# A change to a kernel

A Trainium2 kernel in raw Bass. Each change is traced through the code before it is run; then its result is given, and at the end why.

## The inputs

From the reference program:

~~~python
kernel_name = 'mk_adj_seq_d1_adj_512_18ca49'
_drawn_inputs = setup_inputs
def setup_inputs(seed: int = 0):
    np.random.seed(seed)
    _w = jnp.asarray
    def _rec_inputs():
        import jax
        import jax.numpy as jnp
        _gk = jax.random.key(seed)
        x = -0.0005207 + 1.001 * jax.random.normal(jax.random.fold_in(_gk, 1), (8192, 512), jnp.float32)
        _a = jax.random.bernoulli(jax.random.fold_in(_gk, 2), 0.00195312, (8192, 8192))
        adj = _a.astype(jnp.int32)
        return x, adj
    x, adj = _rec_inputs()
    def _L0_gnn_setup():
        import jax, jax.numpy as jnp
        import numpy as np
        N, DIM = (4096, 512)
        F_OUT = DIM // 8
        HID = int(DIM * 2.0)
        ALPHA = 0.2
        MASK_VAL = -9000000000000000.0
        def _layernorm(x, g, b, eps=1e-05):
            mu = x.mean(-1, keepdims=True)
            var = ((x - mu) ** 2).mean(-1, keepdims=True)
            return (x - mu) * jax.lax.rsqrt(var + eps) * g + b
        key = jax.random.key(seed)
        ks = jax.random.split(key, 8)
        x = jax.random.normal(ks[0], (N, DIM), jnp.float32)
        adj = jax.random.randint(ks[1], (N, N), 0, 2, jnp.int32)
        W = jax.random.normal(ks[2], (DIM, F_OUT), jnp.float32) * 0.1
        a = jax.random.normal(ks[3], (2 * F_OUT, 1), jnp.float32) * 0.1
        fc_w = jax.random.normal(ks[4], (DIM, F_OUT), jnp.float32) * 0.1
        fc_b = jnp.zeros((DIM,), jnp.float32)
        ln1_g = jnp.ones((DIM,), jnp.float32)
        ln1_b = jnp.zeros((DIM,), jnp.float32)
        ln2_g = jnp.ones((DIM,), jnp.float32)
        ln2_b = jnp.zeros((DIM,), jnp.float32)
        fc1_w = jax.random.normal(ks[5], (HID, DIM), jnp.float32) * 0.05
        fc1_b = jnp.zeros((HID,), jnp.float32)
        fc2_w = jax.random.normal(ks[6], (DIM, HID), jnp.float32) * 0.05
        fc2_b = jnp.zeros((DIM,), jnp.float32)
        return dict(x=x, adj=adj, W=W, a=a, fc_w=fc_w, fc_b=fc_b, ln1_g=ln1_g, ln1_b=ln1_b, ln2_g=ln2_g, ln2_b=ln2_b, fc1_w=fc1_w, fc1_b=fc1_b, fc2_w=fc2_w, fc2_b=fc2_b)
    _L0_gnn_all = _L0_gnn_setup()
    _L0_gnn_in = {k: v for k, v in _L0_gnn_all.items() if k in ('W', 'a', 'fc_w', 'fc_b', 'ln1_g', 'ln1_b', 'ln2_g', 'ln2_b', 'fc1_w', 'fc1_b', 'fc2_w', 'fc2_b', )}
    del _L0_gnn_all
    return {
        "x": x,
        "adj": adj,
        "L0_gnn_W": _L0_gnn_in["W"],
        "L0_gnn_a": _L0_gnn_in["a"],
        "L0_gnn_fc_w": _L0_gnn_in["fc_w"],
        "L0_gnn_fc_b": _L0_gnn_in["fc_b"],
        "L0_gnn_ln1_g": _L0_gnn_in["ln1_g"],
        "L0_gnn_ln1_b": _L0_gnn_in["ln1_b"],
        "L0_gnn_ln2_g": _L0_gnn_in["ln2_g"],
        "L0_gnn_ln2_b": _L0_gnn_in["ln2_b"],
        "L0_gnn_fc1_w": _L0_gnn_in["fc1_w"],
        "L0_gnn_fc1_b": _L0_gnn_in["fc1_b"],
        "L0_gnn_fc2_w": _L0_gnn_in["fc2_w"],
        "L0_gnn_fc2_b": _L0_gnn_in["fc2_b"],
    }
def setup_inputs(seed=0):
    import zlib
    import numpy as np
    out = dict(_drawn_inputs(seed))
    spreads = {'L0_gnn_fc_b': (0.0, 0.1),
     'L0_gnn_ln1_g': (1.0, 0.2),
     'L0_gnn_ln1_b': (0.0, 0.1),
     'L0_gnn_ln2_g': (1.0, 0.2),
     'L0_gnn_ln2_b': (0.0, 0.1),
     'L0_gnn_fc1_b': (0.0, 0.1),
     'L0_gnn_fc2_b': (0.0, 0.1)}
    factors = {}
    for name, (base, spread) in spreads.items():
        noise = np.random.default_rng([zlib.crc32(name.encode()), seed]).standard_normal(out[name].shape)
        drawn = base * np.exp(spread * noise) if base else spread * noise
        out[name] = jnp.asarray(drawn.astype(out[name].dtype))
    for name, factor in factors.items():
        out[name] = (out[name] * factor).astype(out[name].dtype)
    return out
~~~

## The kernel

This version passes the check below. Parts that the changes do not touch are left out, as marked.

~~~python
from contextlib import ExitStack
import concourse.bass as bass
from concourse import mybir
F32 = mybir.dt.float32
F32R = mybir.dt.float32r
BF16 = mybir.dt.bfloat16
I32 = mybir.dt.int32
I8 = mybir.dt.int8
U8 = mybir.dt.uint8
U32 = mybir.dt.uint32
FP8 = mybir.dt.float8e4
ALU = mybir.AluOpType
ACT = mybir.ActivationFunctionType
AX_X = mybir.AxisListType.X
RMAX = bass.bass_isa.ReduceOp.max
P = 128
Q = 32
SLOPE = 0.2
EPS = 1e-5
HEADROOM = 48.0
EDGE_BYTE = 0x40
EDGE_WORD = 0x40404040
class Steps:
    def __init__(self, eng, sem, before):
        self.eng, self.sem, self.n = eng, sem, before
    def did(self, ins):
        ins.then_inc(self.sem, 1)
        self.n = self.n + 1
    def wait(self):
        self.eng.wait_ge(self.sem, self.n)
def gat_layer(nc, x, adj, columns, fc_wT, fc_b, fc1_wT, fc2_wT, fc2_b, out):
    N, D = x.shape
    F = fc_wT.shape[0]
    HID = fc1_wT.shape[1]
    KC = D // P
    HC = HID // P
    C1 = F + 1
    PART = 3 * C1
    NB = N // 512
    SUB = 4
    NBL = 16
    STG = 4
    QC = N // 4
    NT = N // P
    RING = 2
    EARLY = 14
    STOCK = 20
    EARLY_AFTER = {6: 0, 14: 1}
    EARLY_BYTES = {7: 0, 15: 1}
    EARLY_TURN = {8: 0, 14: 1}
    EARLY_SIGNS = {11: 0, 12: 1, 13: 2, 14: 3}
    BYTES = 2
    WARM = 40
    CR = 4
    W1_ORDER = (0, 2, 4, 6, 1, 3, 5, 7)
    SPLIT_AT = ((), (), (0,), (2, 4), (6,), (1, 3), (8,), (5, 9), (7, 10), (11,), (12,), (13,), (14,), (15,))
    SPLIT_ORDER = [c for at in SPLIT_AT for c in at]
    def splits(j):
        return SPLIT_AT[j] if 0 <= j < len(SPLIT_AT) else ()
    def act_chunks(n, b):
        return range(1 if n and b in (3, 4, 5) else 2, 4)
    EV = 14
    assert D == 512 and F == 64 and HID == 1024 and N == 8192
    s_dram = nc.dram_tensor("f_src_rows", [1, N], F32).ap()
    with ExitStack() as ctx:
        def sb(name, shape, dt):
            return ctx.enter_context(nc.sbuf_tensor(name, shape, dt))
        def sem(name):
            return ctx.enter_context(nc.semaphore(name))
        with ExitStack() as prep:
            whs = prep.enter_context(nc.sbuf_tensor("whs", [P, NT, F], F32))
            adj_more = prep.enter_context(nc.sbuf_tensor("adj_more", [P, 4, 2048], I32))
            xT = prep.enter_context(nc.sbuf_tensor("xT", [P, 4, 512], F32))
            fcs = prep.enter_context(nc.sbuf_tensor("fcs", [P, D], F32))
        with ExitStack() as staged:
            staged.enter_context(nc.sbuf_tensor("below_staged", [P, 12288], F32))
            adj_last = staged.enter_context(nc.sbuf_tensor("adj_last", [P, 4, 2048], I32))
        with ExitStack() as raw:
            raw.enter_context(nc.sbuf_tensor("below_raw", [P, 8192], F32))
            w2_raw = raw.enter_context(nc.sbuf_tensor("w2_raw", [P, HC, D], F32))
            w1_raw = raw.enter_context(nc.sbuf_tensor("w1_raw", [P, KC, HID], F32))
# ... lines 82 to 122 left out
        acc = ctx.enter_context(nc.psum_tensor("acc", [P, SUB, 512], F32))
        rowp = ctx.enter_context(nc.psum_tensor("rowp", [P, 2, 512], F32))
        turn = ctx.enter_context(nc.psum_tensor("turn", [P, 2, 512], F32))
# ... lines 126 to 132 left out
        def w_of(j):
            return w1_raw[:, j // 2, 512 * (j % 2):512 * (j % 2) + 512] if j < 8 else w2_raw[:, j - 8, :]
# ... lines 135 to 146 left out
        def adj_landed(q):
            if q >= STOCK or EARLY <= q < EARLY + RING:
                return piece_landed[q % RING], 64 * (1 if q < STOCK else (q - STOCK) // RING + 2)
            return early_landed[q if q < EARLY else q - RING], 64
# ... lines 151 to 183 left out
        xT_ready = sem("xT_ready")
        wh_done = sem("wh_done")
        wh_ready = sem("wh_ready")
        table_step = sem("table_step")
        s_stored = sem("s_stored")
# ... lines 189 to 230 left out
        w_low = sem("w_low")
# ... lines 232 to 235 left out
        def _(sp):
            def load_xin(b, u, quarters=(0, 2, 1, 3)):
                for q in quarters:
                    sp.dma_start(xin[u][Q * q:Q * q + Q, :],
                                 x[bass.ds(QC * q + P * b, P), :].rearrange("(p k) d -> p (k d)", k=4))\
                      .then_inc(xin_landed[u], 16)
            def adj_quarters(n, i, qs):
                for q in qs:
                    col = QC * q + 512 * (i // SUB)
                    yield q, adj[bass.ds(n * 512 + (i % SUB) * P, P), col:col + 512].rearrange("(g r) c -> r g c", r=Q)
            def load_piece(n, i, quarters=(0, 1)):
                at = adj_at(16 * n + i)
                for q, rows in adj_quarters(n, i, quarters):
                    sp.dma_start(at[Q * q:Q * q + Q, :].rearrange("r (g c) -> r g c", g=4), rows)\
                      .then_inc(adj_landed(16 * n + i)[0], 16)
            def load_early(q):
                load_piece(q // 16, q % 16, (0, 2, 1, 3))
            def load_srows(n):
                sp.dma_start(srows[:, n % 2, :], s_dram[0:1, bass.ds(n * 512, 512)].to_broadcast([P, 512]))\
                  .then_inc(srow_landed, 16)
            def s_rows_of(q, b0, b1):
                return s_dram[0:1, QC * q + P * b0:QC * q + P * b1].rearrange("a (b p k) -> (a p) b k", p=Q, k=4), \
                    s_tab[Q * q:Q * q + Q, 4 * b0:4 * b1].rearrange("p (b k) -> p b k", k=4)
            def load_w(j):
                src = fc1_wT[P * (j // 2):P * (j // 2) + P, 512 * (j % 2):512 * (j % 2) + 512] if j < 8 \
                    else fc2_wT[P * (j - 8):P * (j - 8) + P, :]
                sp.dma_start(w_of(j), src).then_inc(w_landed[j], 16)
            def load_x(m, p):
                sp.dma_start(xnext[:, :, :],
                             x[bass.ds(m * 512 + p * 256, 256), :].rearrange("(t p) d -> p t d", p=P))\
                  .then_inc(x_landed, 16)
            sp.dma_start(cst[:], columns).then_inc(const_landed, 16)
            for u in range(4):
                load_xin(u, u, (0, 1))
            for i, v in enumerate((fc_b, fc2_b)):
                sp.dma_start(biases[:, i, :], v.to_broadcast([P, D])).then_inc(late_landed, 16)
            for h in range(2):
                sp.dma_start(fcs[F * h:F * h + F, :], fc_wT).then_inc(late_landed, 16)
            for b in range(4, NBL):
                sp.wait_ge(x_turned, 4 * b - 12)
                load_xin(b, b % 4)
                if b in EARLY_AFTER:
                    load_early(EARLY_AFTER[b])
                if b == 8:
                    sp.wait_ge(wh_ready, 4)
                    sp.dma_start(*s_rows_of(0, 0, 4)).then_inc(first_s_stored, 16)
                if b == 10:
                    sp.wait_ge(first_s_stored, 16)
                    load_srows(0)
            for i in range(2, 7):
                load_early(i)
            for i in range(7, 12):
                load_early(i)
            sp.wait_ge(wh_ready, NBL)
            for q in range(4):
                sp.dma_start(*s_rows_of(q, 0 if q else 4, 16)).then_inc(s_stored, 16)
            for i in range(12, EARLY + RING):
                load_early(i)
            sp.wait_ge(s_stored, 64)
            sp.dma_start(snat, s_dram.rearrange("a (t p) -> (a t) p", p=P)).then_inc(s_landed, 16)
            sp.wait_ge(bytes_ready, 8)
            for q in (16, 17):
                load_early(q)
            sp.wait_ge(mask_step, 2)
            load_srows(1)
            sp.wait_ge(bytes_ready, 12)
            for q in (18, 19):
                load_early(q)
            sp.wait_ge(bytes_ready, 14)
            for c in W1_ORDER:
                load_w(c)
            for q in (20, 21):
                sp.wait_ge(bytes_ready, q - 5)
                load_piece(1, q - 16)
            load_x(0, 0)
            def store(m, p):
                sp.dma_start(out[bass.ds(m * 512 + p * 256, 256), :].rearrange("(t p) d -> p t d", p=P),
                             xrows[:, 2 * p:2 * p + 2, :]).then_inc(stored[p], 16)
            def ahead(n, j, last=False):
                if not (last and j >= 8 or 16 * n + j + 8 < STOCK + RING):
                    due = 16 * n + (j + 9 - RING)
                    sp.wait_ge(bytes_ready, due)
                    load_piece(n + (j + 8) // 16, (j + 8) % 16)
                if j == 4 and n and not last:
                    made = 32 * n + 2
                    sp.wait_ge(mask_step, made)
                    load_srows(n + 1)
            for j in range(14, 16):
                ahead(0, j)
            def iteration(n, first=False, last=False):
                for j in range(16):
                    ahead(n, j, last)
                    if first and j < 8:
                        load_w(8 + j)
                    if j == 2 and not first:
                        due = 2 * n - 3
                        sp.wait_ge(out_added, due)
                        store(n - 2, 0)
                    if j == 6:
                        due = 4 * n - 2
                        sp.wait_ge(x1_done, due)
                        load_x(n - 1, 1)
                    if j == 10 and not first:
                        due = 2 * n - 2
                        sp.wait_ge(out_added, due)
                        store(n - 2, 1)
                    if j == 13:
                        due = 4 * n
                        sp.wait_ge(x1_done, due)
                        load_x(n, 0)
# ... lines 346 to 362 left out
        def _(pool):
# ... lines 364 to 369 left out
            def inverse_of(b, s, used):
                pool.wait_ge(stats_done, b + 1)
                if used:
                    pool.wait_ge(wh_ready, b - 1)
                pool.tensor_tensor(rstd[:, s, :], mv[:, s, :, 1], eps[:], ALU.add).then_inc(var_step, 1)
                pool.wait_ge(var_step, b + 1)
                pool.tensor_tensor(rstd[:, s, :], rstd[:, s, :], mhalf[:], ALU.pow).then_inc(rstd_ready, 1)
# ... lines 377 to 383 left out
            def layer_norm(m, p):
                for t in range(2):
                    h = 2 * p + t
                    pool.wait_ge(aggr_done, 4 * m + (h + 1))
                    pool.tensor_tensor(rstd2[:, t:t + 1], mv2[:, t, 1:2], eps[:, 0:1], ALU.add).then_inc(var2_step, 1)
                    pool.wait_ge(var2_step, 4 * m + (h + 1))
                    pool.tensor_tensor(rstd2[:, t:t + 1], rstd2[:, t:t + 1], mhalf[:, 0:1], ALU.pow)\
                        .then_inc(rstd2_ready, 1)
# ... lines 392 to 395 left out
        def _(act):
            def load_xin(b, u):
                for q in (2, 3):
                    act.dma_start(xin[u][Q * q:Q * q + Q, :],
                                  x[bass.ds(QC * q + P * b, P), :].rearrange("(p k) d -> p (k d)", k=4))\
                       .then_inc(xin_landed[u], 16)
            def adj_quarters(n, i, qs):
                for q in qs:
                    col = QC * q + 512 * (i // SUB)
                    yield q, adj[bass.ds(n * 512 + (i % SUB) * P, P), col:col + 512].rearrange("(g r) c -> r g c", r=Q)
            def load_piece(n, i):
                at = adj_at(16 * n + i)
                for q, rows in adj_quarters(n, i, (2, 3)):
                    act.dma_start(at[Q * q:Q * q + Q, :].rearrange("r (g c) -> r g c", g=4), rows)\
                       .then_inc(adj_landed(16 * n + i)[0], 16)
# ... lines 411 to 414 left out
            def move_xT(b, k):
                act.wait_ge(x_turned, 4 * b + (k + 1))
                act.activation(xT[:, k, :], turn[:, k % 2, :], ACT.Copy).then_inc(xT_ready, 1)
            def early_bytes(i, part, parts):
                if not part:
                    act.wait_ge(*adj_landed(i))
                    if i >= BYTES:
                        act.wait_ge(turned, i + 1 - BYTES)
                cols = slice(2048 // parts * part, 2048 // parts * (part + 1))
                done = act.activation(byte_ring[:, i % BYTES, cols].bitcast(I8), adj_at(i)[:, cols], ACT.Sign,
                                      scale=-1.0, bias=0.5)
                if part == parts - 1:
                    done.then_inc(bytes_ready, 1)
            def early_sign(b, k):
                if b == 0 and k == 2:
                    act.wait_ge(srow_landed, 16)
                if k == 2:
                    act.wait_ge(wh_ready, b + 1)
                done = act.activation(sbi[:, b, :, k], srows[:, 0, :], ACT.Sign, bias=d_tab[:, 4 * b + k:4 * b + k + 1])
                if k == 3:
                    done.then_inc(act_signs, 1)
            def piece(b):
                for k in range(4):
                    if b == 0 and k == 3:
                        act.wait_ge(prep_sums, 1)
                    move_xT(b, k)
                    if b in EARLY_BYTES:
                        early_bytes(EARLY_BYTES[b], k, 4)
                    if b in EARLY_SIGNS and k in (1, 3):
                        early_sign(EARLY_SIGNS[b], 2 + k // 2)
# ... lines 445 to 450 left out
            act.activation(u_tab[:, :, 1], d_tab, ACT.Exp, scale=SLOPE, bias=dmax[:, 3:4]).then_inc(exps_done, 1)
            def parts(st, ts=(0, 1)):
                for t in ts:
                    for v in range(2):
                        act.wait_ge(uv_rest, 6 * st + 2 * t + v + 1)
                        c = PART * v + C1 * t
                        act.activation(uv[:, 16 * st:16 * st + 16, c:c + C1], uf[v], ACT.Copy).then_inc(uv_part, 1)
            def load_next(n, i, last=False):
                if not (last and i + RING >= 16):
                    done = 16 * n + (i + 1)
                    act.wait_ge(bytes_ready, done)
                    load_piece(n + (i + RING) // 16, (i + RING) % 16)
            def to_bytes(n, i):
                act.wait_ge(*adj_landed(16 * n + i))
                act.wait_ge(turned, 16 * n + (i + 1 - BYTES))
                act.activation(byte_ring[:, i % BYTES, :].bitcast(I8), adj_at(16 * n + i), ACT.Sign, scale=-1.0, bias=0.5)\
                   .then_inc(bytes_ready, 1)
            def take_signs(n, b):
                if b == 0:
                    act.wait_ge(srow_landed, 16 * n + 16)
                if not (16 * n + b < CR):
                    act.wait_ge(masks_used, 16 * n + (b + 1 - CR))
                for k in act_chunks(n, b):
                    last = act.activation(sbi[:, b % CR, :, k], srows[:, n % 2, :], ACT.Sign,
                                          bias=d_tab[:, 4 * b + k:4 * b + k + 1])
                last.then_inc(act_signs, 1)
# ... lines 477 to 480 left out
            def split_high(j):
                act.wait_ge(w_landed[j], 16)
                if j < 8:
                    act.activation(w1h[:, j // 2, 512 * (j % 2):512 * (j % 2) + 512], w_of(j), ACT.Copy,
                                   scale=lnc[:, 2, j // 2:j // 2 + 1]).then_inc(w_high, 1)
                else:
                    act.activation(w2h[:, j - 8, :], w_of(j), ACT.Copy).then_inc(w_high, 1)
            def move_hT(m, of=turn[:, 1, :]):
                act.wait_ge(h_turned, m + 1)
                act.activation(hT[:], of, ACT.Copy).then_inc(hT_ready, 1)
            def move_h2(m, p, t, of=turn[:, 1, :]):
                act.wait_ge(h2_turned, 4 * m + (2 * p + t + 1))
                act.activation(h2h[:, p, :, P * t:P * t + P], of.rearrange("p (c i) -> p c i", c=KC), ACT.Copy)\
                   .then_inc(h2h_ready, 1)
            def gelu(m, p, h, of=turn[:, 0, :]):
                act.wait_ge(fc1_done, 16 * m + (8 * p + h + 1))
                act.activation(m_f[:, h % 2, :], of[:, 0:256], ACT.Gelu, bias=c1[:, h:h + 1])
                act.activation(m_h[:, h % 2, :], of[:, 0:256], ACT.Gelu, bias=c1[:, h:h + 1])\
                   .then_inc(gelu_done, 1)
            def gelu_of_slot(n, j, halves):
                if j < 8 and halves > 1:
                    gelu(n - 2, 1, j)
                if j >= 8 and halves > 0:
                    gelu(n - 1, 0, j - 8)
            def chain(m, j):
                if j == 4:
                    move_hT(m)
                if j in (7, 8):
                    move_h2(m, 0, j - 7)
                if j in (14, 15):
                    move_h2(m, 1, j - 14)
            def slot(n, j, halves=2, last=False):
                if j >= 1:
                    gelu_of_slot(n, j - 1, halves)
                if halves:
                    chain(n - 1, j)
                if not (last and j >= 13 or n == 0 and j < 1):
                    take_signs(n + (j + 3) // 16, (j + 3) % 16)
                if n == 0 and j in (9, 10):
                    act.wait_ge(bytes_ready, j + 6)
                    load_piece(1, j - 5)
                if not (last and j >= 11 or 16 * n + j + 5 < STOCK):
                    load_next(n + (j + 5) // 16, (j + 5) % 16, last)
                if not (last and j >= 10):
                    to_bytes(n + (j + 6) // 16, (j + 6) % 16)
                if j == 15:
                    gelu_of_slot(n, 15, halves)
            for j in range(16):
                slot(0, j, halves=0)
                if j in (3, 5, 7, 9):
                    parts(2 + j // 6, ((j // 2 + 1) % 2,))
                if j == 10:
                    act.wait_ge(table_step, 9)
                    act.activation(ab_tab[:], ab_tab[:], ACT.Exp).then_inc(exps_done, 1)
                    act.activation(rstd[:, 0, :], mhalf[:], ACT.Gelu)
            for j in range(16):
                slot(1, j, halves=1)
                for c in splits(j):
                    split_high(c)
                if j == 7:
                    act.wait_ge(c1_ready, 1)
            for n in range(2, NB - 1):
                for j in range(16):
                    slot(n, j)
            for j in range(16):
                slot(NB - 1, j, last=True)
            m = NB - 1
            for j in range(8):
                if j == 3:
                    move_hT(m, of=acc[:, 3, :])
                if j >= 6:
                    move_h2(m, 0, j - 6, of=acc[:, 2 + j % 2, :])
# ... lines 553 to 560 left out
        def _(pe):
            def turn_x(b, u, k):
                for c in range(KC):
                    at = 512 * k + P * c
                    mm = pe.transpose(turn[:, k % 2, P * c:P * c + P], xin[u][:, at:at + P], ident[:])
                mm.then_inc(x_turned, 1)
            def weight_sums():
                pe.wait_ge(prep_step, 6)
                for c in range(KC):
                    mm = pe.matmul(rowp[:, 0, 0:66], b1rep[:, c, :], wx[:, c, :], start=(c == 0), stop=(c == KC - 1))
                mm.then_inc(prep_sums, 1)
                pe.wait_ge(prep_step, 11)
                for c in range(KC):
                    mm = pe.matmul(rowp[:, 1, 0:66], ones[:], wx[:, c, :], start=(c == 0), stop=(c == KC - 1))
                mm.then_inc(prep_sums, 1)
            def project_x(b, u, k):
                pe.wait_ge(xT_ready, 4 * b + (k + 1))
                for c in range(KC):
                    mm = pe.matmul(rowp[:, u % 2, 66 * k:66 * k + 66], xT[:, k, P * c:P * c + P], wx[:, c, :],
                                   start=(k == 0 and c == 0), stop=(c == KC - 1), skip_group_check=True)
                if k == 3:
                    mm.then_inc(wh_done, 1)
            def piece(b, u, landed):
                pe.wait_ge(xin_landed[u], landed)
                for k in range(4):
# ... lines 586 to 592 left out
                    if k == 0:
                        pe.wait_ge(wh_ready, b - 1)
            pe.wait_ge(const_made, 2)
            for i in range(WARM):
# ... lines 597 to 613 left out
            project_x(NBL - 1, 3, 3)
            pe.wait_ge(wh_ready, NBL)
            for g in range(8):
                mm = pe.matmul(turn[:, 1, :], ones[:], whs[:, 8 * g:8 * g + 8, :].rearrange("p t f -> p (t f)"),
                               start=(g == 0), stop=(g == 7))
            mm.then_inc(wsum_done, 1)
            def attend(n, b):
                pe.wait_ge(mask_step, 32 * n + (2 * b + 2))
                if n == 0:
                    pe.wait_ge(uv_rest, 6 * (b // 4) + 6)
                for s in range(SUB):
                    if b == 0 and not (n == 0):
                        pe.wait_ge(evac_step, EV * n + (s + 1 - EV))
                    for k in range(4):
                        c = 4 * b + k
                        pe.matmul(acc[:, s, 0:PART], eb[:, (b // 4) % 2, b % 4, P * s:P * s + P, k], uv[:, c, 0:PART],
                                  start=(c == 0), stop=(c == NT - 1), skip_group_check=True)
                        mm = pe.matmul(acc[:, s, PART:2 * PART], sbm[:, b % CR, P * s:P * s + P, k],
                                       uv[:, c, PART:2 * PART], start=False, stop=(c == NT - 1), skip_group_check=True)
                mm.then_inc(masks_used, 1)
            def turn_h(m, to=turn[:, 1, :]):
                pe.wait_ge(evac_step, EV * m + EV)
                if not (m == 0):
                    pe.wait_ge(h2l_ready, 4 * m)
                for s in range(SUB):
                    mm = pe.transpose(to[:, P * s:P * s + P], hcat[:, s, :].bitcast(F32), ident[:])
                mm.then_inc(h_turned, 1)
            def fc(m, p, t, to=turn[:, 1, :]):
                if p == 0 and t == 0:
                    pe.wait_ge(hT_ready, m + 1)
                if p == 1 and t == 0:
                    pe.wait_ge(h2l_ready, 4 * m + 2)
                if t:
                    pe.wait_ge(x1_done, 4 * m + (2 * p + 1))
                rows = hT[:, P * (2 * p + t):P * (2 * p + t) + P]
                pe.matmul(to, rows, fch[:], start=True, stop=False)
                pe.matmul(to, rows, fcl[:], start=False, stop=True).then_inc(fc_done, 1)
            def turn_h2(m, p, t, to=turn[:, 1, :]):
                pe.wait_ge(xhat2_ready, 4 * m + (2 * p + t + 1))
                if t == 0:
                    pe.wait_ge(x1_done, 4 * m + (2 * p + 2))
                else:
                    pe.wait_ge(h2l_ready, 4 * m + (2 * p + 1))
                for c in range(KC):
                    mm = pe.transpose(to[:, P * c:P * c + P], xhat[:, t, P * c:P * c + P], ident[:])
                mm.then_inc(h2_turned, 1)
            def fc1(m, p, h, to=turn[:, 0, :], free=0):
                if h == 0:
                    pe.wait_ge(h2l_ready, 4 * m + (2 * p + 2))
                if not (m == 0 and p == 0 and h == 0):
                    pe.wait_ge(gelu_done, 16 * m + (8 * p + h - free))
                for c in range(KC):
                    w, wl = w1h[:, c, P * h:P * h + P], w1l[:, c, P * h:P * h + P]
                    pe.matmul(to[:, 0:256], w, h2h[:, p, c, :], start=(c == 0), stop=False)
                    pe.matmul(to[:, 0:256], w, h2l[:, p, c, :], start=False, stop=False)
                    mm = pe.matmul(to[:, 0:256], wl, h2h[:, p, c, :], start=False, stop=(c == KC - 1))
                mm.then_inc(fc1_done, 1)
            def fc2(m, p, h):
                pe.wait_ge(m_ready, 16 * m + (8 * p + h + 1))
                if h == 0 and not (m == 0 and p == 0):
                    pe.wait_ge(out_added, 2 * m + p)
                for t in range(2):
                    hi, lo = m_h[:, h % 2, P * t:P * t + P], m_l[:, h % 2, P * t:P * t + P]
                    pe.matmul(rowp[:, t, :], hi, w2h[:, h, :], start=(h == 0), stop=False)
                    pe.matmul(rowp[:, t, :], hi, w2l[:, h, :], start=False, stop=False)
                    mm = pe.matmul(rowp[:, t, :], lo, w2h[:, h, :], start=False, stop=(h == HC - 1))
                if h == HC - 1:
                    mm.then_inc(fc2_done, 1)
            def chain(m, j):
                if j == 3:
                    turn_h(m)
                if j in (4, 5):
                    fc(m, 0, j - 4)
                if j in (6, 7):
                    turn_h2(m, 0, j - 6)
                if j in (11, 12):
                    fc(m, 1, j - 11)
                if j in (13, 14):
                    turn_h2(m, 1, j - 13)
            def slot(n, j, halves=2):
                if j:
                    attend(n, j)
                if halves:
                    chain(n - 1, j)
                if j < 8 and halves > 1:
                    fc1(n - 2, 1, j)
                if j >= 8:
                    fc1(n - 1, 0, j - 8)
                if j == 0 and halves > 1:
                    fc2(n - 2, 0, 7)
                if 1 <= j < 9 and halves > 1:
                    fc2(n - 2, 1, j - 1)
                if j >= 9:
                    fc2(n - 1, 0, j - 9)
                if j == 0:
                    attend(n, j)
            def fc1_bias(j):
                pe.wait_ge(w_landed[j], 16)
                for i in range(4):
                    h = 4 * (j % 2) + i
                    mm = pe.matmul(rowp[:, 0, h:h + 1], w_of(j)[:, P * i:P * i + P], lnc[:, 3, j // 2:j // 2 + 1],
                                   start=(j == 0 and i == 0), stop=(j >= 6), skip_group_check=True)
                mm.then_inc(c1_done, 1)
            for b in range(16):
                if b == 8:
                    pe.wait_ge(s_landed, 16)
                    pe.transpose(turn[:, 0, 0:NT], snat, ident[0:NT, 0:NT]).then_inc(s_turned, 1)
                attend(0, b)
            for j in range(16):
                if j == 8:
                    pe.wait_ge(w_low, SPLIT_ORDER.index(6) + 1)
                if j == 9:
                    pe.wait_ge(c1_ready, 1)
                if j >= 9:
                    pe.wait_ge(w_low, SPLIT_ORDER.index(j - 1) + 1)
                if j < 4:
                    for c in W1_ORDER[2 * j:2 * j + 2]:
                        fc1_bias(c)
                slot(1, j, halves=1)
            pe.wait_ge(w_low, 16)
            for n in range(2, NB):
                for j in range(16):
                    slot(n, j)
            m = NB - 1
            for j in range(8):
                if j == 3:
                    turn_h(m, to=acc[:, 3, :])
# ... lines 741 to 767 left out
        def _(dve):
# ... lines 769 to 801 left out
            def keep_wh(b, u):
                dve.wait_ge(rstd_ready, b + 1)
                dve.wait_ge(wh_done, b + 1)
                got = rowp[:, u % 2, 0:264].rearrange("p (k f) -> p k f", k=4)
                dve.tensor_tensor(wh_scaled[:, u % 2], got, rstd[:, u % 2, :].unsqueeze(2).to_broadcast([P, 4, F + 2]), ALU.mult)\
                   .then_inc(wh_step, 1)
                dve.wait_ge(wh_step, b + 1)
                dve.tensor_tensor(whs[:, bass.ds(4 * b, 4), :], wh_scaled[:, u % 2, :, 0:F],
                                  crow[:, 0:F].unsqueeze(1).to_broadcast([P, 4, F]), ALU.add)
                dve.tensor_tensor(sd_tab[:, :, bass.ds(4 * b, 4)].rearrange("p v t -> p t v"), wh_scaled[:, u % 2, :, F:F + 2],
                                  crow[:, F:F + 2].unsqueeze(1).to_broadcast([P, 4, 2]), ALU.add).then_inc(wh_ready, 1)
            def split_fc():
                dve.wait_ge(late_landed, 16 * 4)
                dve.tensor_copy(fch[:], fcs[:]).then_inc(fc_high, 1)
                dve.wait_ge(fc_high, 1)
                dve.tensor_tensor(fcl[:], fcs[:], fch[:].bitcast(F32), ALU.subtract)
            stats(0, 0, 0)
            stats(1, 0, 1)
            tab = Steps(dve, table_step, 0)
            def uv_rows(st, t):
                if t == 0 and st:
                    dve.wait_ge(uv_rest, 6 * st)
                for v in range(2):
                    us = u_tab[:, 16 * st:16 * st + 16, v:v + 1]
# ... lines 826 to 829 left out
                    else:
                        c = PART * v + C1 * (t - 1)
                        dve.wait_ge(uv_part, 4 * st + 2 * t + v - 1)
                        rest = uf[v] if t == 1 else uv[:, 16 * st:16 * st + 16, c + C1:c + 2 * C1]
                        dve.tensor_tensor(rest, uf[v], uv[:, 16 * st:16 * st + 16, c:c + C1], ALU.subtract)\
                           .then_inc(uv_rest, 1)
            def row_tables():
                dve.wait_ge(s_turned, 1)
                tab.did(dve.tensor_scalar(t_tab, turn[:, 0, 0:NT], dmax[:, 1:2], None, ALU.add))
                tab.wait()
                tab.did(dve.scalar_tensor_tensor(lt_tab, t_tab, SLOPE, t_tab, ALU.mult, ALU.max))
                tab.wait()
                tab.did(dve.tensor_tensor(ab_tab[:, :, 0], t_tab, lt_tab, ALU.subtract))
                tab.did(dve.scalar_tensor_tensor(ab_tab[:, :, 1], t_tab, SLOPE, lt_tab, ALU.mult, ALU.subtract))
                tab.did(dve.tensor_reduce(wsum[:], turn[:, 1, :].rearrange("p (t f) -> p f t", f=F), AX_X, ALU.add))
            def turn_piece(n, i):
                st = i // SUB
                dve.wait_ge(bytes_ready, 16 * n + (i + 1))
                if i % SUB == 0 and not (16 * n + 4 * st < 8):
                    dve.wait_ge(masks_used, 16 * n + (4 * st - 4))
                g = 4 * (i % SUB)
                dst = edges[:, st % 2, :].rearrange("p (b g r) -> p g b r", b=4, r=Q)[:, g:g + 4, :, :]
                dve.transpose(dst, byte_ring[:, i % BYTES, :].bitcast(U32).rearrange("p (g b w) -> p g b w", g=4, b=4))\
                   .then_inc(turned, 1)
            def own_signs(n, b):
                if not (16 * n + b < CR):
                    dve.wait_ge(masks_used, 16 * n + (b + 1 - CR))
                if b == 0:
                    dve.wait_ge(srow_landed, 16 * n + 16)
                for k in range(act_chunks(n, b).start):
                    last = dve.tensor_scalar(sbu[:, b % CR, :, k], srows[:, n % 2, :], nd_tab[:, 4 * b + k:4 * b + k + 1],
                                             float(EDGE_BYTE), ALU.is_lt, ALU.mult)
                last.then_inc(dve_signs, 1)
            def masks(n, b):
                at = 32 * n + 2 * b
                st = b // 4
                e = edges[:, st % 2, 512 * (b % 4):512 * (b % 4) + 512]
                sg = signs[:, b % CR, :]
                if b % 4 == 0:
                    dve.wait_ge(turned, 16 * n + (4 * st + 4))
                dve.wait_ge(act_signs, 16 * n + (b + 1))
                dve.wait_ge(dve_signs, 16 * n + (b + 1))
                dve.scalar_tensor_tensor(sg, e, EDGE_WORD, sg, ALU.bitwise_and, ALU.bitwise_and).then_inc(mask_step, 1)
                dve.wait_ge(mask_step, at + 1)
                dve.scalar_tensor_tensor(e, e, EDGE_WORD, sg, ALU.bitwise_and, ALU.bitwise_xor).then_inc(mask_step, 1)
            def sum_parts(m):
                ev = Steps(dve, evac_step, EV * m)
                dve.wait_ge(masks_used, 16 * m + 16)
                for s in range(SUB):
                    ev.did(dve.tensor_reduce(red[:, s, :, :], accp[:, s, :, :, :], AX_X, ALU.add))
            def attention_rows(m, half):
                ev = Steps(dve, evac_step, EV * m + (SUB + 5 * half))
                none, total, inverse = den[:, 0, :], den[:, 1, :], den[:, 2, :]
                if half:
                    ev.wait()
                    ev.did(dve.tensor_tensor(hp, none.unsqueeze(2).to_broadcast([P, SUB, F]),
                                             wsum[:].unsqueeze(1).to_broadcast([P, SUB, F]), ALU.mult))
                    ev.wait()
                    ev.did(dve.tensor_tensor(num[:, :, 0:F], num[:, :, 0:F], hp, ALU.add))
                    ev.wait()
                    ev.did(dve.tensor_tensor(hp, num[:, :, 0:F], inverse.unsqueeze(2).to_broadcast([P, SUB, F]),
                                             ALU.mult))
                    ev.wait()
                    ev.did(dve.tensor_copy(hcat[:, :, 0:F], hp))
                    ev.wait()
                    ev.did(dve.tensor_tensor(hcat[:, :, F:2 * F], hp, hcat[:, :, 0:F].bitcast(F32), ALU.subtract))
                    return
                ev.wait()
                ab = ab_tab[:, bass.ds(4 * m, 4), :].unsqueeze(3).to_broadcast([P, SUB, 2, C1])
                ev.did(dve.tensor_tensor(red, red, ab, ALU.mult))
                ev.wait()
                ev.did(dve.tensor_tensor(num, red[:, :, 0, :], red[:, :, 1, :], ALU.add))
                ev.wait()
                ev.did(dve.tensor_scalar(none, num[:, :, F], 0.0, None, ALU.is_equal))
                ev.wait()
                ev.did(dve.scalar_tensor_tensor(total, none, float(N), num[:, :, F], ALU.mult, ALU.add))
                ev.wait()
                ev.did(dve.reciprocal(inverse, total))
            def split_low(j):
                dve.wait_ge(w_high, SPLIT_ORDER.index(j) + 1)
                raw = w_of(j)
                if j < 8:
                    dve.wait_ge(c1_done, W1_ORDER.index(j) + 1)
                    cols = slice(512 * (j % 2), 512 * (j % 2) + 512)
                    dve.scalar_tensor_tensor(w1l[:, j // 2, cols], raw, lnc[:, 2, j // 2:j // 2 + 1],
                                             w1h[:, j // 2, cols].bitcast(F32), ALU.mult, ALU.subtract)\
                       .then_inc(w_low, 1)
                else:
                    dve.tensor_tensor(w2l[:, j - 8, :], raw, w2h[:, j - 8, :].bitcast(F32), ALU.subtract)\
                       .then_inc(w_low, 1)
            def bias_x(m, p):
                dve.wait_ge(x_landed, 32 * m + (16 * p + 16))
                dve.tensor_tensor(xnext[:], xnext[:], biases[:, 0:1, :].to_broadcast([P, 2, D]), ALU.add)\
                   .then_inc(x_biased, 1)
            def bias_out(m, p):
                dve.wait_ge(xhat2_ready, 4 * m + (2 * p + 2))
                xr = xrows[:, 2 * p:2 * p + 2, :]
                dve.tensor_tensor(xr, xr, biases[:, 1:2, :].to_broadcast([P, 2, D]), ALU.add).then_inc(out_biased, 1)
            def add_out(m, p):
                dve.wait_ge(out_biased, 2 * m + (p + 1))
                dve.wait_ge(fc2_done, 2 * m + (p + 1))
                xr = xrows[:, 2 * p:2 * p + 2, :]
                dve.tensor_tensor(xr, rowp[:, :, :], xr, ALU.add).then_inc(out_added, 1)
            def add_attention(m, p, t, of=turn[:, 1, :]):
                at = 4 * m + (2 * p + t + 1)
                if t == 0:
                    dve.wait_ge(x_biased, 2 * m + (p + 1))
                    if not (m == 0):
                        dve.wait_ge(stored[p], 16 * m)
                dve.wait_ge(fc_done, at)
                xr = xrows[:, 2 * p + t, :]
                dve.tensor_tensor(xr, of, xnext[:, t, :], ALU.add).then_inc(x1_done, 1)
                dve.wait_ge(x1_done, at)
                dve.bn_stats(stat[:, t, :], xr).then_inc(bn_done, 1)
                dve.wait_ge(bn_done, at)
                dve.bn_aggr(mv2[:, t, :], stat[:, t, :]).then_inc(aggr_done, 1)
            def normalise2(m, p, t):
                dve.wait_ge(rstd2_ready, 4 * m + (2 * p + t + 1))
                dve.tensor_scalar(xhat[:, t, :], xrows[:, 2 * p + t, :], mv2[:, t, 0:1], rstd2[:, t:t + 1],
                                  ALU.subtract, ALU.mult).then_inc(xhat2_ready, 1)
            def low_h2(m, p, t, of=turn[:, 1, :]):
                dve.wait_ge(h2h_ready, 4 * m + (2 * p + t + 1))
                dve.tensor_tensor(h2l[:, p, :, P * t:P * t + P], of.rearrange("p (c i) -> p c i", c=KC),
                                  h2h[:, p, :, P * t:P * t + P].bitcast(F32), ALU.subtract).then_inc(h2l_ready, 1)
            def low_m(m, p, h):
                dve.wait_ge(gelu_done, 16 * m + (8 * p + h + 1))
                dve.tensor_tensor(m_l[:, h % 2, :], m_f[:, h % 2, :], m_h[:, h % 2, :].bitcast(F32), ALU.subtract)\
                   .then_inc(m_ready, 1)
            def slot(n, j, halves=2, last=False):
                m = n - 1
                def turns(*ahead):
                    for i in ahead:
                        if not (last and j + i >= 16):
                            turn_piece(n + (j + i) // 16, (j + i) % 16)
                def low_m_of(j):
                    if j < 8 and halves > 1:
                        low_m(n - 2, 1, j)
                    if j >= 8 and halves > 0:
                        low_m(n - 1, 0, j - 8)
                if j == 0 and halves > 1:
                    low_m(n - 2, 0, 7)
                if j == 1 and halves > 1:
                    add_out(n - 2, 0)
                if j == 9 and halves > 1:
                    add_out(n - 2, 1)
                if not (last and j >= 13 or n == 0 and j < 1):
                    own_signs(n + (j + 3) // 16, (j + 3) % 16)
                if halves:
                    if j in (7, 8):
                        low_h2(m, 0, j - 7)
                    if j in (14, 15):
                        low_h2(m, 1, j - 14)
                if j:
                    low_m_of(j - 1)
                if halves:
                    if j in (5, 6):
                        add_attention(m, 0, j - 5)
                    if j in (12, 13):
                        add_attention(m, 1, j - 12)
                if j % 4 == 0 and not (n == 0 and j == 0):
                    turns(4, 5)
                if j % 4 in (1, 2):
                    turns(5)
                if not (last and j >= 14 or n == 0 and j < 2):
                    masks(n + (j + 2) // 16, (j + 2) % 16)
                if halves:
                    if j < 2:
                        attention_rows(m, j)
                    if j in (5, 6):
                        normalise2(m, 0, j - 5)
                    if j in (12, 13):
                        normalise2(m, 1, j - 12)
                    if j == 3:
                        bias_x(m, 0)
                    if j == 10:
                        bias_x(m, 1)
                    if j == 11:
                        bias_out(m, 0)
                if j == 2 and halves > 1:
                    bias_out(m - 1, 1)
                if j == 15:
                    sum_parts(n)
            for b in range(NBL):
# ... lines 1013 to 1021 left out
                if b == 3:
                    dve.wait_ge(wh_ready, 4)
                    tab.did(dve.tensor_scalar(nd_tab[:, 0:16], d_tab[:, 0:16], -1.0, None, ALU.mult))
                    tab.wait()
            dve.wait_ge(wh_ready, NBL)
            tab.did(dve.tensor_reduce(dmax[:, 0:1], d_tab, AX_X, ALU.max))
            tab.did(dve.tensor_scalar(nd_tab[:, 16:NT], d_tab[:, 16:NT], -1.0, None, ALU.mult))
# ... lines 1029 to 1044 left out
            turn_piece(0, 4)
            turn_piece(0, 5)
            for j in range(16):
                slot(0, j, halves=0)
                if j in (2, 4, 6):
                    uv_rows(2, j // 2 - 1)
                if j in (6, 8, 10):
                    uv_rows(3, j // 2 - 3)
                if j == 1:
                    dve.wait_ge(wsum_done, 1)
                if j == 9:
                    row_tables()
            dve.wait_ge(exps_done, 2)
            for j in range(16):
                slot(1, j, halves=1)
                if j == 5:
                    dve.wait_ge(c1_done, 8)
                    dve.tensor_tensor(c1[:], rowp[:, 0, 0:HC], b1c, ALU.add).then_inc(c1_ready, 1)
                for c in splits(j - 1):
                    split_low(c)
            for n in range(2, NB - 1):
                for j in range(16):
                    slot(n, j)
            for j in range(16):
                slot(NB - 1, j, last=True)
            m = NB - 1
            low_m(m - 1, 0, 7)
# ... lines 1072 to 1104 left out
_INS = ["x", "adj", "columns", "fc_wT", "fc_b", "fc1_wT", "fc2_wT", "fc2_b"]
def kernel(x, adj, L0_gnn_W, L0_gnn_a, L0_gnn_fc_w, L0_gnn_fc_b, L0_gnn_ln1_g, L0_gnn_ln1_b, L0_gnn_ln2_g,
# ... lines 1107 to 1111 left out
    def columns(v):
        return np.asarray(v).reshape(-1, 128).T
# ... lines 1114 to 1125 left out
    for name in _INS:
        v = np.ascontiguousarray(given[name])
        arrays[f"in_{name}"] = v
        args.append(nc.dram_tensor(f"in_{name}", v.shape, mybir.dt.from_np(v.dtype), kind="ExternalInput").ap())
    args.append(nc.dram_tensor("out_rows", arrays["in_x"].shape, mybir.dt.float32, kind="ExternalOutput").ap())
# ... lines 1131 to 1134 left out
~~~

## The check

Each version is built for the chip and then run in the instruction-level simulator with its race detector on. The run must end, and the outputs must be finite and agree with the reference within bounds. A version can fail by a data race, a semaphore race, a deadlock, NaN or inf, wrong values, a read of memory that it has not written, or a refusal by the build. The simulator fills memory that was never written with NaN and refuses most reads of bytes that still belong to an earlier tile.

## Change 1, to the kernel above

~~~diff
--- before.py
+++ after.py
@@ -53,8 +53,11 @@
     WARM = 40
     CR = 4
     W1_ORDER = (0, 2, 4, 6, 1, 3, 5, 7)
-    SPLIT_AT = ((), (), (0,), (2, 4), (6,), (1, 3), (8,), (5, 9), (7, 10), (11,), (12,), (13,), (14,), (15,))
+    SPLIT_AT = ((), (), (), (), (0, 2), (4, 6), (1,), (8,), (3, 9), (5, 10), (7, 11), (12,), (13,), (14,), (15,))
     SPLIT_ORDER = [c for at in SPLIT_AT for c in at]
+    def splits_for(j):
+        needs = [c for c in range(8) if c % 2 == 0 or j >= 12] + ([j - 1] if j > 8 else [])
+        return max(SPLIT_ORDER.index(c) for c in needs) + 1
     def splits(j):
         return SPLIT_AT[j] if 0 <= j < len(SPLIT_AT) else ()
     def act_chunks(n, b):
@@ -271,9 +274,15 @@
                 sp.dma_start(biases[:, i, :], v.to_broadcast([P, D])).then_inc(late_landed, 16)
             for h in range(2):
                 sp.dma_start(fcs[F * h:F * h + F, :], fc_wT).then_inc(late_landed, 16)
+            def store_s(st):
+                sp.wait_ge(wh_ready, 4 * st + 4)
+                for q in range(0 if st else 1, 4):
+                    sp.dma_start(*s_rows_of(q, 4 * st, 4 * st + 4)).then_inc(s_stored, 16)
             for b in range(4, NBL):
                 sp.wait_ge(x_turned, 4 * b - 12)
                 load_xin(b, b % 4)
+                if b in (9, 13):
+                    store_s((b - 9) // 4)
                 if b in EARLY_AFTER:
                     load_early(EARLY_AFTER[b])
                 if b == 8:
@@ -284,14 +293,13 @@
                     load_srows(0)
             for i in range(2, 7):
                 load_early(i)
+            store_s(2)
             for i in range(7, 12):
                 load_early(i)
-            sp.wait_ge(wh_ready, NBL)
-            for q in range(4):
-                sp.dma_start(*s_rows_of(q, 0 if q else 4, 16)).then_inc(s_stored, 16)
+            store_s(3)
             for i in range(12, EARLY + RING):
                 load_early(i)
-            sp.wait_ge(s_stored, 64)
+            sp.wait_ge(s_stored, 16 * 15)
             sp.dma_start(snat, s_dram.rearrange("a (t p) -> (a t) p", p=P)).then_inc(s_landed, 16)
             sp.wait_ge(bytes_ready, 8)
             for q in (16, 17):
@@ -325,8 +333,8 @@
             def iteration(n, first=False, last=False):
                 for j in range(16):
                     ahead(n, j, last)
-                    if first and j < 8:
-                        load_w(8 + j)
+                    if first and 2 <= j < 10:
+                        load_w(8 + j - 2)
                     if j == 2 and not first:
                         due = 2 * n - 3
                         sp.wait_ge(out_added, due)
@@ -533,8 +541,29 @@
                     act.wait_ge(table_step, 9)
                     act.activation(ab_tab[:], ab_tab[:], ACT.Exp).then_inc(exps_done, 1)
                     act.activation(rstd[:, 0, :], mhalf[:], ACT.Gelu)
+            FETCH = ((5,), (), (6,), (7,), (8,), (), (9,), (10,), (11,), (12,), (13, 14), (15,))
+            CONVERT = ((6,), (), (7,), (8,), (), (9,), (10,), (11,), (12,), (13, 14), (15,), (16, 17))
+            TAKE = ((3,), (4,), (5,), (6, 7), (), (8,), (9,), (10,), (11,), (12,), (13,), (14,))
+            def second_block(j):
+                if j >= 9:
+                    gelu_of_slot(1, j - 1, 1)
+                if j == 1:
+                    move_hT(0)
+                for b in TAKE[j]:
+                    take_signs(1, b)
+                for i in FETCH[j]:
+                    load_next(1 + i // 16, i % 16)
+                if j in (4, 5):
+                    move_h2(0, 0, j - 4)
+                for i in CONVERT[j]:
+                    to_bytes(1 + i // 16, i % 16)
+                if j == 11:
+                    load_next(2, 0)
             for j in range(16):
-                slot(1, j, halves=1)
+                if j < 12:
+                    second_block(j)
+                else:
+                    slot(1, j, halves=1)
                 for c in splits(j):
                     split_high(c)
                 if j == 7:
@@ -693,7 +722,9 @@
             def slot(n, j, halves=2):
                 if j:
                     attend(n, j)
-                if halves:
+                if n == 1 and j < 8:
+                    chain(0, j + 2 if 1 <= j < 6 else 0)
+                elif halves:
                     chain(n - 1, j)
                 if j < 8 and halves > 1:
                     fc1(n - 2, 1, j)
@@ -720,12 +751,10 @@
                     pe.transpose(turn[:, 0, 0:NT], snat, ident[0:NT, 0:NT]).then_inc(s_turned, 1)
                 attend(0, b)
             for j in range(16):
-                if j == 8:
-                    pe.wait_ge(w_low, SPLIT_ORDER.index(6) + 1)
                 if j == 9:
                     pe.wait_ge(c1_ready, 1)
-                if j >= 9:
-                    pe.wait_ge(w_low, SPLIT_ORDER.index(j - 1) + 1)
+                if j >= 8:
+                    pe.wait_ge(w_low, splits_for(j))
                 if j < 4:
                     for c in W1_ORDER[2 * j:2 * j + 2]:
                         fc1_bias(c)
@@ -975,7 +1004,7 @@
                 if not (last and j >= 13 or n == 0 and j < 1):
                     own_signs(n + (j + 3) // 16, (j + 3) % 16)
                 if halves:
-                    if j in (7, 8):
+                    if j in (7, 8) and n > 1:
                         low_h2(m, 0, j - 7)
                     if j in (14, 15):
                         low_h2(m, 1, j - 14)
@@ -986,10 +1015,15 @@
                         add_attention(m, 0, j - 5)
                     if j in (12, 13):
                         add_attention(m, 1, j - 12)
-                if j % 4 == 0 and not (n == 0 and j == 0):
-                    turns(4, 5)
-                if j % 4 in (1, 2):
-                    turns(5)
+                if n == 1 and j in (8, 9, 10):
+                    turns(4)
+                    if j == 10:
+                        turns(5)
+                else:
+                    if j % 4 == 0 and not (n == 0 and j == 0):
+                        turns(4, 5)
+                    if j % 4 in (1, 2):
+                        turns(5)
                 if not (last and j >= 14 or n == 0 and j < 2):
                     masks(n + (j + 2) // 16, (j + 2) % 16)
                 if halves:
@@ -1055,8 +1089,53 @@
                 if j == 9:
                     row_tables()
             dve.wait_ge(exps_done, 2)
+            def second_block(j):
+                if j == 0:
+                    attention_rows(0, 0)
+                    attention_rows(0, 1)
+                    own_signs(1, 3)
+                    turn_piece(1, 4)
+                    masks(1, 2)
+                if j == 1:
+                    own_signs(1, 4)
+                    masks(1, 3)
+                    turn_piece(1, 5)
+                if j == 2:
+                    own_signs(1, 5)
+                    bias_x(0, 0)
+                    turn_piece(1, 6)
+                    add_attention(0, 0, 0)
+                if j == 3:
+                    own_signs(1, 6)
+                    turn_piece(1, 7)
+                    masks(1, 4)
+                    normalise2(0, 0, 0)
+                    masks(1, 5)
+                    add_attention(0, 0, 1)
+                if j == 4:
+                    own_signs(1, 7)
+                    masks(1, 6)
+                    normalise2(0, 0, 1)
+                    low_h2(0, 0, 0)
+                    masks(1, 7)
+                    turn_piece(1, 8)
+                if j == 5:
+                    own_signs(1, 8)
+                    low_h2(0, 0, 1)
+                    turn_piece(1, 9)
+                if j == 6:
+                    own_signs(1, 9)
+                    turn_piece(1, 10)
+                if j == 7:
+                    own_signs(1, 10)
+                    turn_piece(1, 11)
+                    masks(1, 8)
+                    masks(1, 9)
             for j in range(16):
-                slot(1, j, halves=1)
+                if j < 8:
+                    second_block(j)
+                else:
+                    slot(1, j, halves=1)
                 if j == 5:
                     dve.wait_ge(c1_done, 8)
                     dve.tensor_tensor(c1[:], rowp[:, 0, 0:HC], b1c, ALU.add).then_inc(c1_ready, 1)
~~~

### Trace

1. The diff in order.
 - `SPLIT_AT` and `SPLIT_ORDER` are reordered; `splits_for(j)` is new (`w_high`, `w_low` counts).
 - SP: the `s_tab` stores become four `store_s(st)` calls, and `s_stored` is waited at 240.
 - SP: `load_w(8..15)` moves from j 0..7 to j 2..9 (`w2_raw`, `w_landed`).
 - ACT: block 1, j<12, uses FETCH/CONVERT/TAKE tables (adjacency ring, `byte_ring`, `signs`, `turn` bank 1).
 - PE: block 1's chain runs two slots earlier for j 1..5; the `w_low` waits change.
 - DVE: `low_h2` at j 7, 8 only for n>1; turns at j 8..10 altered; `second_block` for j<8.

2. s stores. `range(0 if st else 1, 4)` gives 3+4+4+4 = 15 DMAs, so `16 * 15` is the full total. The q=0, st=0 rows go by `first_s_stored`, waited at b==10 on the same SP before `snat` is read. `store_s(0)` waits `wh_ready` 4 and reads columns 0..15; `store_s(1)` waits 8, `store_s(2)` 12, `store_s(3)` 16. DVE writes columns `4*b..4*b+3`, so an early DMA never touches a column still being written. x blocks 0..13 are already issued, and of them `wh_ready` 8 needs only blocks 0..8. No cycle. The loads 12..15 still follow `wh_ready` 16.

3. Adjacency pieces. After slot(0,15) ACT has loaded its half through piece 22 and converted through 21 (`bytes_ready` 22). FETCH then loads 23 (j0), 24 (j2), 25, 26, 27 (j6), 28, 29, 30 (j9), 31 and 32 (j10), 33 and 34 (j11); slot(1,12) does `load_next(2,1)`, piece 35. None is skipped or doubled. CONVERT sets `bytes_ready` to 23 (j0), 24 (j2), 25 (j3), 26 (j5), 27, 28, 29 (j8), 31 (j9), 32 (j10), 34 (j11); slot(1,12) converts piece 34. Each `load_next` finds its count already produced: at j10 `load_next(1,14)` wants 31, made at j9; at j11 `load_next(2,0)` wants 33, made just before it.

4. `to_bytes` waits for `turned >= q-1`. DVE leaves block 0 at `turned` 20. Then pieces 20..27 are turned at j 0..7, 28 at 8, 29 at 9, 30 and 31 at 10, 32 and 33 at 12. Piece 22 at ACT j0 wants 21 (DVE j0). Piece 24 at j3 wants 23 (DVE j2). Piece 30 at j9 wants 29 (DVE slot 8). Pieces 32 and 33 at j11 want 31 and 32, both from DVE slot 10. Does DVE slot 10 wait on ACT j11? Its `turns(5)` wants `bytes_ready` 32 from ACT j10 and its `low_m` wants `gelu_done` 2, also ACT j10. No cycle. Edge reuse: `turn_piece(1,8)` waits `masks_used` 20, the fourth attend of block 1, which frees edge half 0; `turn_piece(1,12)` waits 24.

5. Signs and masks. TAKE yields 3,4,5,6,7,8,...,14, then slot(1,12) takes 15. `own_signs` yields 3..10 at j 0..7, then 11 at slot 8. Masks are 2 (j0), 3 (j1), 4 and 5 (j3), 6 and 7 (j4), 8 and 9 (j7), 10 in slot 8. `masks(1,4)` wants `turned` 24, set by `turn_piece(1,7)` directly before it. `masks(1,8)` wants 28, set by `turn_piece(1,11)`. `masks(1,12)` in slot 10 wants 32, and both turns precede it. ACT's pair 6,7 at j3 wants `masks_used` 19 and 20, hence `attend(1,3)`, whose masks are made at DVE j1. `masks(1,7)` then has `act_signs` 24 from ACT j3.

6. The early chain. DVE j0 runs both halves of `attention_rows`; half 0 starts at `evac_step` 4 and adds 5, half 1 starts from 9 with a wait and reaches 14. PE slot 1 attends, then `turn_h(0)` waits 14. ACT j1 `move_hT(0)` waits `h_turned` 1; PE slot 2 `fc(0,0,0)` waits `hT_ready` 1; DVE j2 `add_attention(0,0,0)` waits `fc_done` 1. PE slot 3 `fc(0,0,1)` waits `x1_done` 1. DVE j3 places `masks(1,5)` before `add_attention(0,0,1)`; `act_signs` 22 comes from ACT j2. PE slot 4 attends 4 (DVE j3), then `turn_h2(0,0,0)` waits `xhat2_ready` 1 and `x1_done` 2. ACT j4 `move_h2`, DVE j4 `low_h2`; PE slot 5 `turn_h2(0,0,1)` waits `xhat2_ready` 2 and `h2l_ready` 1. ACT j5 moves it before converting piece 25, and DVE j5 runs `low_h2` before `turn_piece(1,9)`. Every reader of `turn` bank 1 is waited for before its next writer. The old bank contents are read for `wsum` in `row_tables`, before DVE's evacuation steps.

7. Does a step vanish or happen twice? `low_h2` in slot(1,8) is guarded by `n > 1`; PE chain(0,8) is empty; ACT gelus 8, 9, 10 fall at j 9, 10, 11 and slot(1,12) takes 11. `bias_x(0,0)` moved to DVE j2 with its `x_landed` 16 wait. None is lost.

8. Weights. SP reaches `load_w(8)` after `bytes_ready` 25 (ACT j3), 9 after 26 (j5), 10 after 27 and `mask_step` 34, 11 after 28 (j7), 12 after 29 (j8), ahead of the `x1_done` 2 wait, 13 after 30 (j9), 14 after 31 (j9), 15 after 32 (j10). ACT splits 8 at j7, 9 at j8, 10 at j9, 11 at j10, 12 at j11, 13 at j12, 14 at j13, 15 at j14: each load is due earlier. `SPLIT_ORDER` is 0,2,4,6,1,8,3,9,5,10,7,11,12..15. The overlay lines of `w1h`, `w1l`, `w2h`, `w2l` are left out; all loads and splits of second weights are later than or equal to their former slots, and `split_low` keeps its `c1_done` wait.

9. `splits_for`: j=8 gives 4 (columns of even pieces, as `fc1` h 0..3 reads); 9 gives 6; 10 gives 8; 11 gives 10; 12 gives 12 (piece 7 is index 10, 11 is index 11); 13..15 give 13..15. DVE finishes `SPLIT_AT[j-1]` at the end of slot j: 6 at slot 8, 8 at 9, 10 at 10, 12 at 11. DVE slot 8 needs `masks_used` 24, attend 7, before PE's wait at j=9. DVE slot 9 needs `gelu_done` 1 from ACT j9, itself from `fc1(0,0,0)` in PE slot 8. DVE slot 11 needs attend 10 and gelu 3 (`fc1` in PE slot 10). The wait at each PE j is met by DVE slot j-1, never by one that needs PE j.

10. `c1`: all eight `fc1_bias` precede PE slot 4; DVE j5 reads `rowp` bank 0 after `c1_done` 8; PE waits `c1_ready` before `fc2` at j=9. ACT waits `c1_ready` at j7, before the first gelu. SP's `load_x(0,1)` overwrites `xnext` only after `x1_done` 2.

11. Left out: `adj_at`, the overlays, Pool's loop, and any further wait on `s_stored`. Printed `layer_norm` follows `aggr_done` and adapts to the earlier chain. No fault was found. The riskiest new access is the early reuse of `turn` bank 1 in slots 1..5, closed by `pe.wait_ge(evac_step, EV * m + EV)`, the `hT_ready`, `x1_done` and `h2l_ready` waits. The forecast is a pass, with residual risk in the unseen overlays.

Verdict before the run: it passes the check (chance of passing: 85 in 100).

### Result

The version passed the check. It also gave the right result on a Trainium2 chip.

## Why change 1 passed

A near version failed with a data race:

~~~text
RaceCondition: Single-core race (core 0)
WRITE(adj_last) without proper synchronization with prior op READ(xT) which is PE instruction #557, but this WRITE is only synchronized with PE instructions through #436. The current op is SDMA packets on HWDGE queue of SP (qSPDynamicHW) engines 0,1,2,3,4,5,6,7,8,9,10,11,12,13,14,15 (#122 on engine 0).
Prior Instruction I-5581 :  PE Matmult wait:S[xT_ready]>=64 out=[dt.float32@rowp_set+710:[[1024, 128], [1, 66]]] in=[dt.float32@m_f_set:[[512, 128], [1, 66]], dt.float32@xT_set+1536:[[2048, 128], [1, 128]]] start_tensor_calc=False stop_tensor_calc=False tile_size=(128, 128) tile_position=(0, 0) 
[cut]
~~~

From that version to this one:

~~~diff
--- before.py
+++ after.py
@@ -282,6 +282,6 @@
                 sp.wait_ge(x_turned, 4 * b - 12)
                 load_xin(b, b % 4)
-                if b in (9, 12, 14):
-                    store_s((b - 9) // 2)
+                if b in (9, 13):
+                    store_s((b - 9) // 4)
                 if b in EARLY_AFTER:
                     load_early(EARLY_AFTER[b])
@@ -294,9 +294,10 @@
             for i in range(2, 7):
                 load_early(i)
+            store_s(2)
             for i in range(7, 12):
                 load_early(i)
+            store_s(3)
             for i in range(12, EARLY + RING):
                 load_early(i)
-            store_s(3)
             sp.wait_ge(s_stored, 16 * 15)
             sp.dma_start(snat, s_dram.rearrange("a (t p) -> (a t) p", p=P)).then_inc(s_landed, 16)
@@ -541,6 +542,6 @@
                     act.activation(ab_tab[:], ab_tab[:], ACT.Exp).then_inc(exps_done, 1)
                     act.activation(rstd[:, 0, :], mhalf[:], ACT.Gelu)
-            FETCH = ((5,), (), (6,), (7,), (8,), (9,), (10,), (11,), (12,), (13,), (14, 15), (16,))
-            CONVERT = ((6,), (), (7,), (8,), (), (9,), (10,), (11,), (12,), (13,), (14, 15), (16, 17))
+            FETCH = ((5,), (), (6,), (7,), (8,), (), (9,), (10,), (11,), (12,), (13, 14), (15,))
+            CONVERT = ((6,), (), (7,), (8,), (), (9,), (10,), (11,), (12,), (13, 14), (15,), (16, 17))
             TAKE = ((3,), (4,), (5,), (6, 7), (), (8,), (9,), (10,), (11,), (12,), (13,), (14,))
             def second_block(j):
@@ -557,4 +558,6 @@
                 for i in CONVERT[j]:
                     to_bytes(1 + i // 16, i % 16)
+                if j == 11:
+                    load_next(2, 0)
             for j in range(16):
                 if j < 12:
~~~

The place most easily broken is the reuse of `xT`. `adj_last` starts above `below_staged`, 12288 words; in the other printed stack `whs` (4096) and `adj_more` (8192) put `xT` at word 12288 too, if both stacks start at the same base. An adjacency piece loaded into the part of `adj_last` that lies over `xT` must therefore follow the last projection of x.

The old code had `sp.wait_ge(wh_ready, NBL)` before `load_early(12..15)`. The change deletes that line, but `store_s(3)` stands in the same place, and its first line waits `wh_ready` for 4*3+4 = 16. DVE raises that only after `wh_done` 16, which PE raises on the k=3 projection of block 15.

The near version put `store_s(3)` after those loads, so its latest `wh_ready` wait before them was 12, from `store_s(2)` at b=14. The message names the SP write of `adj_last` against a PE read of `xT` with `xT_ready>=64`, exactly block 15's last piece, ordered only through PE #436. The pieces concerned are likely among 12 to 15, since `adj_at` is left out. The rule is in the message: a DMA write needs a semaphore path from the earlier PE reader. `xT_ready`, `x_turned` and issue order on SP do not supply it.

The trace in hindsight. The forecast was right. Step 2 holds the deciding fact, "The loads 12..15 still follow `wh_ready` 16", but it does not say that this protects `xT` from `adj_last`. Step 11 names `turn` bank 1 as the riskiest access instead and leaves the real one among "unseen overlays", although the printed shapes give the overlap. Steps 8 and 11 rested on left-out overlay lines and `adj_at`; the result settles those doubts for this version in the simulator, and the chip run gave the right result. The piece counts, `w_low` thresholds and chain waits of steps 3 to 9 recount correctly.

To carry over. When a wait is deleted or moved along with a store, list the later DMAs on that queue that it also guarded, and work out from the overlay sizes which old tensor each of them overwrites and who reads it last.
